# A change to a kernel

A Trainium2 kernel in Tile. Each change is traced through the code before it is run; then its result is given, and at the end why.

## The inputs

From the reference program:

~~~python
kernel_name = 'mk_seq_preln_d1_jaxref_r8_1b1e2f'
_drawn_inputs = setup_inputs
def setup_inputs(seed: int=0):
    np.random.seed(seed)
    _w = jnp.asarray
    def _L0_attn_setup():
        import jax, jax.numpy as jnp
        import numpy as np
        B, T, D = (2, 256, 128)
        H = 16
        HD = D // H
        key = jax.random.key(seed)
        ks = jax.random.split(key, 6)
        s = D ** (-0.5)
        x = jax.random.normal(ks[0], (B, T, D), dtype=jnp.float32)
        Wq = jax.random.normal(ks[1], (D, D), dtype=jnp.float32) * s
        Wk = jax.random.normal(ks[2], (D, D), dtype=jnp.float32) * s
        Wv = jax.random.normal(ks[3], (D, D), dtype=jnp.float32) * s
        Wo = jax.random.normal(ks[4], (D, D), dtype=jnp.float32) * s
        bo = jnp.zeros((D,), dtype=jnp.float32)
        return {'x': x, 'Wq': Wq, 'Wk': Wk, 'Wv': Wv, 'Wo': Wo, 'bo': bo}
    _L0_attn_in = _L0_attn_setup()
    def _L0_ffn_setup():
        import jax, jax.numpy as jnp
        import numpy as np
        TEMPERATURE = 1.0
        TOPK = 2
        key = jax.random.key(seed)
        ks = jax.random.split(key, 6)
        S, B, H, F, E = (256, 4, 128, 512, 8)
        x = jax.random.normal(ks[0], (S, B, H), dtype=jnp.float32)
        gate_w = jax.random.normal(ks[1], (E, H), dtype=jnp.float32) * (1.0 / np.sqrt(H))
        w1 = jax.random.normal(ks[2], (E, H, F), dtype=jnp.float32) * (1.0 / np.sqrt(H))
        b1 = jnp.zeros((E, F), dtype=jnp.float32)
        w2 = jax.random.normal(ks[3], (E, F, H), dtype=jnp.float32) * (1.0 / np.sqrt(F))
        b2 = jnp.zeros((E, H), dtype=jnp.float32)
        return {'x': x, 'gate_w': gate_w, 'w1': w1, 'b1': b1, 'w2': w2, 'b2': b2}
    _L0_ffn_in = _L0_ffn_setup()
    _d = {'L0_attn_x': _L0_attn_in['x'], 'L0_attn_Wq': _L0_attn_in['Wq'], 'L0_attn_Wk': _L0_attn_in['Wk'], 'L0_attn_Wv': _L0_attn_in['Wv'], 'L0_attn_Wo': _L0_attn_in['Wo'], 'L0_attn_bo': _L0_attn_in['bo'], 'L0_ffn_gate_w': _L0_ffn_in['gate_w'], 'L0_ffn_w1': _L0_ffn_in['w1'], 'L0_ffn_b1': _L0_ffn_in['b1'], 'L0_ffn_w2': _L0_ffn_in['w2'], 'L0_ffn_b2': _L0_ffn_in['b2']}
    _x0 = _d['L0_attn_x']
    _d['L0_attn_x'] = jax.random.normal(jax.random.fold_in(jax.random.key(seed), 1), (8, 512, 128), dtype=_x0.dtype)
    del _x0
    return _d
def setup_inputs(seed=0):
    import zlib
    import numpy as np
    out = dict(_drawn_inputs(seed))
    spreads = {'L0_attn_bo': (0.0, 0.1), 'L0_ffn_b1': (0.0, 0.274), 'L0_ffn_b2': (0.0, 0.1)}
    factors = {}
    for name, (base, spread) in spreads.items():
        noise = np.random.default_rng([zlib.crc32(name.encode()), seed]).standard_normal(out[name].shape)
        drawn = base * np.exp(spread * noise) if base else spread * noise
        out[name] = jnp.asarray(drawn.astype(out[name].dtype))
    for name, factor in factors.items():
        out[name] = (out[name] * factor).astype(out[name].dtype)
    return out
~~~

## The kernel

This version passes the check below. Parts that the changes do not touch are left out, as marked.

~~~python
from contextlib import ExitStack
import concourse.bass as bass
import concourse.tile as tile
from concourse import mybir
from concourse.bass import ts
from concourse.masks import make_identity
from concourse._compat import with_exitstack
F32 = mybir.dt.float32
I32 = mybir.dt.int32
BF16 = mybir.dt.bfloat16
AF = mybir.ActivationFunctionType
ALU = mybir.AluOpType
AX = mybir.AxisListType
PSUM = bass.MemoryType.PSUM
DRAM = bass.MemoryType.DRAM
P = 128
EPS = 1e-5
NEG = -1e30
BIG, SMALL = 2.0 ** 24, 2.0 ** -27
@with_exitstack
def preln_attn_moe(ctx: ExitStack, tc: tile.TileContext, x, wq, wk, wv, wo, bo,
                   gate_w, w1, b1, w2, b2, out):
    nc = tc.nc
    V = nc.vector
    B, T, D = x.shape
    E, _, F = w1.shape
    H, HD = 16, 8
    NT = T // P
    G, HG = 4, 4
    NP = H // 2
    FC = F // P
    SCALE = HD ** -0.5
    KS = 72
    KO = KS + 2
    LEVELS = ((96, 1, 4), (KO, 4, 4), (KO + 8, 16, 4), (KO + 10, 64, 2))
    LEAD = 0.55
    WARM = (40, 75, 4)
    XB = 3
    S_UNITS = (
# ... lines 40 to 43 left out
    T_UNITS = (
# ... lines 45 to 48 left out
    GROUPS = ((0, 1, 2, 3, 4, 5, 6), (7,))
    def tiles_of(n):
        return (2 * n * T + E * (P - 1)) // P
    def sure_tiles(n):
        return -(-(2 * n * T - E * (P - 1)) // P)
    STEPS = []
# ... lines 55 to 57 left out
        given = sum(m for j, _, m, _ in STEPS if j == k)
        STEPS.append((k, b, tiles_of(n) - given if last else sure_tiles(n) // 4 * 4 - given, last))
    MAXT = max(m for _, _, m, _ in STEPS)
    WROW = F + FC + D
    XROW = D + 2
    NTOK = max(len(g) for g in GROUPS) * T
    ROOM = (len(GROUPS[0]) * T + P, T)
    SPARE = E - 1
    const = ctx.enter_context(tc.tile_pool(name="const", bufs=1))
    work = ctx.enter_context(tc.tile_pool(name="work", bufs=2))
    small = ctx.enter_context(tc.tile_pool(name="small", bufs=2))
    dram = ctx.enter_context(tc.tile_pool(name="dram", bufs=2, space=DRAM))
    slots = ctx.enter_context(tc.tile_pool(name="slots", bufs=1, space=DRAM))
    ps_sc = ctx.enter_context(tc.tile_pool(name="ps_sc", bufs=4, space=PSUM))
    ps_mm = ctx.enter_context(tc.tile_pool(name="ps_mm", bufs=3, space=PSUM))
    ps_o = ctx.enter_context(tc.tile_pool(name="ps_o", bufs=1, space=PSUM))
    idle_bf = const.tile([P, 2 * P], BF16, tag="idlebf", name="idle_bf")
    V.memset(idle_bf, 0.0)
    def keep_warm(n, name):
        idle = ps_mm.tile([P, T], F32, tag="mm", name=f"idle_{name}")
        for _ in range(n):
            nc.tensor.matmul(
                idle[:, : 2 * P], lhsT=idle_bf[:, :P], rhs=idle_bf, start=True, stop=True
            )
    def load_x(b):
        t = const.tile([P, NT, D], F32, tag=f"x{b}", name=f"x_{b}")
        nc.sync.dma_start(out=t, in_=x[b].rearrange("(c p) d -> p c d", p=P))
        return t
    xt = {0: load_x(0)}
    def load_w(w, name):
        t = const.tile([P, D], F32, tag=name, name=name)
        nc.sync.dma_start(out=t, in_=w)
        return t
    wq_sb, wk_sb = load_w(wq, "wq_sb"), load_w(wk, "wk_sb")
    wv_sb, wo_sb = load_w(wv, "wv_sb"), load_w(wo, "wo_sb")
    bo_sb = const.tile([P, D], F32, tag="bo", name="bo_sb")
    nc.sync.dma_start(out=bo_sb, in_=bo.partition_broadcast(P))
    xt[1] = load_x(1)
    ident = const.tile([P, P], F32, tag="ident", name="ident")
    make_identity(nc, ident)
    ident_bf = const.tile([P, P], BF16, tag="identbf", name="ident_bf")
    nc.vector.tensor_copy(ident_bf, ident)
    mhalf = const.tile([P, NT], F32, tag="mhalf", name="mhalf")
    nc.gpsimd.memset(mhalf, -0.5)
    ones = const.tile([P, E], F32, tag="ones", name="ones")
    nc.vector.memset(ones, 1.0)
    rev = const.tile([P, NT, E], F32, tag="rev", name="rev")
    VC = HD + 1
    q2_buf, k2_buf, va_buf, pm_buf = [], [], [], []
    ones_bf = const.tile([P, P], BF16, tag="onesbf", name="ones_bf")
    nc.gpsimd.memset(ones_bf, 1.0)
    step = BIG / SMALL
    feature = []
    for s in range(2):
        f = const.tile([P, P], BF16, tag=f"feature{s}", name=f"feature_{s}")
        nc.gpsimd.memset(f, 0.0)
        feature.append(f)
    for k in range(2):
        nc.gpsimd.affine_select(
            out=feature[1], in_=feature[1], pattern=[[0, P]], compare_op=ALU.not_equal,
            fill=1.0, base=-(KS + k), channel_multiplier=1,
        )
    for row, size, radix in LEVELS:
        for digit in range(radix):
            of_k = 1.0 / step * step ** (digit - 1)
            of_q = -(BIG * step if digit == 0 else SMALL * step ** (2 - digit))
            for s, value in ((0, of_q), (1, of_k)):
                if digit == (radix - 1, 0)[s]:
                    continue
                f = feature[s].rearrange("p (n i) -> p n i", i=size)
                nc.gpsimd.affine_select(
                    out=f, in_=f, pattern=[[1, P // size], [0, size]],
                    compare_op=ALU.not_equal, fill=value, base=radix * row - digit,
                    channel_multiplier=-radix,
                )
    empty = const.tile([P, XROW], F32, tag="empty", name="empty")
    nc.gpsimd.memset(empty[:, :D], 0.0)
    nc.gpsimd.memset(empty[:, D : D + 1], -1.0)
    nc.gpsimd.memset(empty[:, D + 1 :], float(NTOK))
    def packed_buffers(k):
        q2 = const.tile([P, H, T], BF16, tag=f"q2{k}", name=f"q2{k}")
        k2 = const.tile([P, H, T], BF16, tag=f"k2{k}", name=f"k2{k}")
        for g in range(G):
            for s, t in enumerate((q2, k2)):
                (nc.vector if s == 0 else nc.gpsimd).tensor_copy(
                    t[64:, ts(g, HG)].rearrange("p h (t i) -> p (h t) i", i=P),
                    feature[s][64:].unsqueeze(1).to_broadcast([P - 64, HG * NT, P]),
                )
        q2_buf.append(q2)
        k2_buf.append(k2)
        va = const.tile([P, NT, H, VC], F32, tag=f"va{k}", name=f"va{k}")
        nc.gpsimd.memset(va[:, :, :, HD:], 1.0)
        va_buf.append(va)
        pm = const.tile([P, HG, 4, 4], F32, tag=f"pm{k}", name=f"pm{k}")
        nc.gpsimd.memset(pm, NEG)
        pm_buf.append(pm)
    packed_buffers(0)
    def mm_tile(name):
        return ps_mm.tile([P, T], F32, tag="mm", name=name)
    lower_bf = const.tile([P, P], BF16, tag="lowerbf", name="lower_bf")
    number = const.tile([P, MAXT, E], F32, tag="number", name="number")
    place_no = const.tile([P, MAXT], F32, tag="placeno", name="place_no")
    room = [const.tile([P, E + 1], F32, tag=f"room{k}", name=f"room{k}") for k in range(2)]
    token = const.tile([P, NT], F32, tag="token", name="token")
    gwT = const.tile([P, E], F32, tag="gwT", name="gwT")
    b1T = const.tile([P, E, FC], F32, tag="b1T", name="b1T")
    wrows = slots.tile([E, P, WROW], F32, tag="wrows", name="wrows")
    w2_sb = const.tile([P, FC * E * D], F32, tag="w2", name="w2_sb")
    xs, ys = [], []
    for k in range(2):
        n = E * ROOM[k] + SPARE * P
        xs.append(slots.tile([n, XROW], F32, tag=f"xs{k}", name=f"xs{k}"))
        ys.append(slots.tile([2 * NTOK + MAXT * P, D], F32, tag=f"ys{k}", name=f"ys{k}"))
    def setup():
# ... lines 172 to 195 left out
        gw_raw = const.tile([E, D], F32, tag="gwraw", name="gw_raw")
        nc.sync.dma_start(out=gw_raw, in_=gate_w)
        b1_raw = const.tile([E * FC, P], F32, tag="b1raw", name="b1_raw")
        nc.sync.dma_start(out=b1_raw, in_=b1.rearrange("e (c f) -> (e c) f", f=P))
        yield 0.4
        for dst, src, n in ((gwT, gw_raw, E), (b1T, b1_raw, E * FC)):
            pt = mm_tile(f"setup_{dst.name}")
            nc.tensor.transpose(pt[:, :n], src, ident[:n, :n])
            nc.vector.tensor_copy(
                dst if n == E else dst.rearrange("p e c -> p (e c)"), pt[:, :n]
            )
        pieces, after = [], []
# ... lines 208 to 215 left out
        for k, c0 in ((0, E * ROOM[0] // P), (1, 0)):
# ... lines 217 to 223 left out
        for n, (dst, src) in enumerate(pieces[:2] + after + pieces[2:]):
            yield 0.6 + 0.055 * n
            nc.sync.dma_start(out=dst, in_=src)
    def layernorm_T(src, name, t, each):
        stats = small.tile([P, NT, 6], F32, tag="stats", name=f"stats_{name}")
        mv = small.tile([P, NT, 2], F32, tag="mv", name=f"mv_{name}")
        for c in range(NT):
            nc.vector.bn_stats(stats[:, c, :], src[:, c, :])
            nc.vector.bn_aggr(mv[:, c, :], stats[:, c, :])
            yield t[0] + each * (c + 1)
        rstd = small.tile([P, NT], F32, tag="rstd", name=f"rstd_{name}")
        ve = small.tile([P, NT], F32, tag="ve", name=f"ve_{name}")
        nc.vector.tensor_scalar(ve, mv[:, :, 1], EPS, None, ALU.add)
        nc.gpsimd.tensor_tensor(rstd, ve, mhalf, ALU.pow)
        yield t[1]
        xn = work.tile(
            [P, NT, D if name[0] == "a" else XROW], F32, tag=f"xn{name[0]}", name=f"xn_{name}",
            bufs=1 if name[0] == "a" else XB,
        )
        for c in range(NT):
            nc.vector.tensor_scalar(
                xn[:, c, :D], src[:, c, :], mv[:, c, 0:1], rstd[:, c : c + 1],
                ALU.subtract, ALU.mult,
            )
            if c < NT - 1:
                yield t[1] + each * (c + 1)
        yield t[2]
        pt = mm_tile(f"xnTp_{name}")
        for c in range(NT):
            nc.tensor.transpose(pt[:, ts(c, P)], xn[:, c, :D], ident)
        xnT = work.tile([P, T], F32, tag=f"xnT{name[0]}", name=f"xnT_{name}", bufs=1)
        nc.scalar.copy(xnT, pt)
        return xn, xnT
    packed, shifted, attended, added = set(), set(), set(), set()
    def project():
        arranged = {}
        def arrange(k, groups):
            for s, w in enumerate((wq_sb, wk_sb)):
                t = const.tile([P, D], F32, tag=f"w{k}{s}", name=f"w_{k}_{s}")
                nc.scalar.copy(
                    t.rearrange("k (g d h) -> k g d h", g=groups, d=HD),
                    w.rearrange("k (g h d) -> k g d h", g=groups, d=HD),
                )
                arranged[k, s] = t
        arrange(0, G)
        keep_warm(WARM[0], "rows")
        for b in range(B):
# ... lines 271 to 278 left out
            pool, n = (slots, G) if b == 0 else (dram, 1)
            q_parts = pool.tile([n, 5, HD, H // n, T], BF16, tag=f"qparts{n}", name=f"qparts_{b}")
            k_parts = pool.tile([n, 3, HD, H // n, T], BF16, tag=f"kparts{n}", name=f"kparts_{b}")
# ... lines 282 to 284 left out
            def dense(s):
                pq[s] = mm_tile(f"pq_{b}_{s}")
                w = arranged[min(b, 1), s]
                nc.tensor.matmul(pq[s], lhsT=w, rhs=xnT, start=True, stop=True)
                part[s] = work.tile([P, 3, T], BF16, tag="part", name=f"part_{b}_{s}")
                nc.scalar.copy(part[s][:, 0, :], pq[s])
            def first_rest(s):
                rest[s] = work.tile([P, T], F32, tag="rest", name=f"rest_{b}_{s}")
                nc.vector.tensor_tensor(rest[s], pq[s], part[s][:, 0, :], ALU.subtract)
            def last_parts(s):
                nc.scalar.copy(part[s][:, 1, :], rest[s])
                (nc.vector if b == 0 else nc.gpsimd).tensor_tensor(
                    part[s][:, 2, :], rest[s], part[s][:, 1, :], ALU.subtract
                )
            queue = (nc.sync, nc.scalar if b == 0 else nc.sync)
            def to_dram(s, g):
                dst = (q_parts, k_parts)[s]
                rows = P // dst.shape[0]
                for m, at in ((3, 0), (2, 3))[: 2 - s]:
                    queue[s].dma_start(
                        out=dst[g, at : at + m].rearrange("c d h t -> (d h) c t"),
                        in_=part[s][ts(g, rows), 0:m, :],
                    )
            def pack(s, g):
                src = (q_parts, k_parts)[s]
                heads = H // src.shape[0]
                for r in range(3):
                    o = r if s == 0 else 0
                    place = (q2_buf, k2_buf)[s][b % 2][24 * r : 24 * r + 24, ts(g, heads)]
                    nc.sync.dma_start(
                        out=place,
                        in_=src[g, o : o + 3].rearrange("c d h t -> (c d) h t"),
                    )
# ... lines 318 to 330 left out
            else:
# ... lines 332 to 334 left out
                for g in range(G):
                    if g + 1 < G:
                        to_dram(0, g + 1)
                    for s in range(2):
                        pack(s, g)
                yield b - 1.18
            nc.gpsimd.tensor_tensor(
                xt[b], xt[b], bo_sb.unsqueeze(1).to_broadcast([P, NT, D]), ALU.add
            )
            assert b < 2 or (b - 2, G - 1, 2) in shifted
            yield b - 0.99
            assert b < 2 or (b - 2, G - 1) in attended
            if b > 0:
                pack(0, 0)
                pack(1, 0)
            if b > 1:
                nc.sync.dma_start(
                    out=q2_buf[b % 2][KS:KO].rearrange("p h (t i) -> p (h t) i", i=2 * P),
                    in_=idle_bf[:2].unsqueeze(1).to_broadcast([2, H * 2, 2 * P]),
                )
            packed.add(b)
# ... lines 356 to 367 left out
            if b == 0:
                keep_warm(WARM[1], "packed")
    def shifts():
        late = []
        def transposed(b, g, nh):
            pt = mm_tile(f"nmTp_{b}_{g}").bitcast(BF16)
            nc.tensor.transpose(
                pt[:32, :P], nh.rearrange("p l n u t -> p (l n u t)"), ident_bf
            )
            nmT = small.tile([32, P], BF16, tag="nmT", name=f"nmT_{b}_{g}")
            nc.scalar.copy(nmT, pt[:32, :P])
            late.append(lambda: rows(b, g, nmT))
        def rows(b, g, nmT):
            for l in range(2):
                (nc.scalar if b == 0 else nc.sync).dma_start(
                    out=q2_buf[b % 2][KS + l : KS + l + 1, HG * g : HG * g + HG],
                    in_=nmT[16 * l : 16 * l + 16],
                )
            shifted.add((b, g, 2))
        for b in range(B):
            for g in range(G):
                t0 = b - LEAD + g / G + (0.1 if b == 0 < g else 0.0)
                yield t0
                assert b in packed
                q2, k2 = q2_buf[b % 2], k2_buf[b % 2]
                pm = pm_buf[g % 2].rearrange("p (u n) t k -> p u n (t k)", u=2)
                for pr in range(2):
                    n = 2 * g + pr
                    for i, unit in enumerate(S_UNITS):
                        yield t0 + (3 * pr + i) / 24
                        for v, bank in enumerate(unit):
                            ps = ps_sc.tile(
# ... lines 400 to 428 left out
                nm = small.tile([P, 2, 2, NT], F32, tag="nm", name=f"nm_{b}_{g}")
                for odd in range(2):
                    nc.vector.tensor_reduce(
                        nm.rearrange("p u n (a o) -> p (u n) a o", o=2)[:, :, :, odd],
                        pm_buf[g % 2].rearrange("p h (o a) k -> p h o a k", o=2)[:, :, odd],
                        AX.X, ALU.max, negate=True,
                    )
                nh = small.tile([P, 2, 2, 2, NT], BF16, tag="nh", name=f"nh_{b}_{g}")
                nu = nm.rearrange("p u n t -> p n u t")
                V.tensor_copy(nh[:, 0], nu)
                V.tensor_tensor(nh[:, 1], nu, nh[:, 0], ALU.subtract)
                late.append(lambda b=b, g=g, nh=nh: transposed(b, g, nh))
        while late:
            late.pop(0)()
            yield B - LEAD + 0.05
    indirect = [None]
    def in_order(ins):
        if indirect[0] is not None:
            tc.add_manual_dep(
                ins.ins, indirect[0].ins.name,
                mybir.DependencyInfo(
                    mybir.DependencyClass.NoSync, mybir.DependencyReason.DATA
                ),
                reason="what GpSimd was given before goes first",
            )
        indirect[0] = ins
    def attend():
        products, late, on = [], [], {}
        po = ps_o.tile([P, T], F32, tag="po", name="po")
        V.memset(po, 0.0)
        def go_on():
            ready = late[:1]
            del late[:1]
            if products:
                products.pop(0)()
            for step in ready:
                step()
        def at_cols(pt, unit, u, at, W):
            v = u if len(unit) == 2 else 0
            return pt[:, v, at : at + W]
        def product(b, g, pts, unit, first, last):
            va = va_buf[b % 2]
            for j in sorted({j for bank in unit for _, j, _ in bank}):
                W = T - j * P
                for pr in range(2):
                    for bank in unit:
                        for u, i, at in bank:
                            if i != j:
                                continue
                            h = 2 * pr + u
                            nc.tensor.matmul(
                                po[32 * h : 32 * h + VC, j * P :],
                                lhsT=va[:, j, HG * g + h, :],
                                rhs=at_cols(pts[pr], unit, u, at, W),
                                start=(first and j == 0), stop=(last and j == 2),
                            )
            if last:
                ob = work.tile([P, T], F32, tag="ob", name=f"ob_{b}_{g}", bufs=1)
                nc.scalar.copy(ob, po)
                late.append(lambda: divide(b, ob, g))
                if g == G - 1:
                    added.add(b)
        def divide(b, ob, g):
            if g == 0:
                on[b] = work.tile([P, NT, D], F32, tag="on", name=f"on_{b}", bufs=1)
# ... lines 494 to 497 left out
            rd = small.tile([P, NT * HG], F32, tag="rd", name=f"rd_{b}_{g}")
# ... lines 499 to 509 left out
        def out_T(b):
            pt = mm_tile(f"oTp_{b}")
            for t in range(NT):
                nc.tensor.transpose(pt[:, ts(t, P)], on[b][:, t, :], ident)
            oT = work.tile([P, T], F32, tag="oT", name=f"oT_{b}", bufs=1)
            nc.scalar.copy(oT, pt)
            late.append(lambda: out_project(b, oT))
        def out_project(b, oT):
            pp = mm_tile(f"pp_{b}")
            for t in range(NT):
                nc.tensor.matmul(
                    pp[:, ts(t, P)], lhsT=oT[:, ts(t, P)], rhs=wo_sb, start=True,
                    stop=True,
                )
            nc.vector.tensor_tensor(
                xt[b], pp.rearrange("p (c d) -> p c d", c=NT), xt[b], ALU.add
            )
        for b in range(B):
            for g in range(G):
# ... lines 529 to 531 left out
                for i, unit in enumerate(T_UNITS):
                    pts = []
                    for pr in range(2):
                        yield b + g / G + (2 * i + pr + 0.5) / 24
                        n = 2 * g + pr
                        pt = work.tile(
                            [P, 2, T], F32, tag="pt", name=f"pt_{b}_{n}_{i}", bufs=6
                        )
                        for v, bank in enumerate(unit):
                            ps = ps_sc.tile(
                                [P, T], F32, tag="sc", name=f"st_{b}_{n}_{i}_{v}"
                            )
                            for u, j, at in bank:
# ... lines 545 to 549 left out
                                if j < NT - 1:
                                    nc.tensor.matmul(
                                        ps[:, at + P : at + T - j * P],
                                        lhsT=k2[:KO, h, k], rhs=q2[:KO, h, (j + 1) * P :],
                                        start=False, stop=True, skip_group_check=True,
                                    )
                            nc.scalar.activation(pt[:, v, :], ps, AF.Exp, scale=SCALE)
                        pts.append(pt)
                        go_on()
                    products.append(lambda b=b, g=g, pts=pts, unit=unit, i=i: product(
# ... lines 560 to 566 left out
    gate = const.tile([P, B, 2, NT], F32, tag="gate", name="gate")
    pick = const.tile([P, B, 2, NT * E], F32, tag="pick", name="pick")
    xn2, carry, slot, owner, begin = {}, {}, {}, {}, {}
    row_no, slot_no, given = {}, {}, {}
    scatters, gathers = {}, {0: [], 1: []}
    def route():
        for b in range(B):
# ... lines 574 to 576 left out
            step = 0.012 if b >= B - 2 else 0.018 if given_out else 0.025
            def soon(steps=1.0, step=step):
                now[0] += steps * step
                return now[0]
# ... lines 581 to 592 left out
            def t8(tag, dtype=F32):
                return small.tile([P, NT, E], dtype, tag=tag, name=f"{tag}_{b}", bufs=1)
            def t1(tag):
                return small.tile([P, NT], F32, tag=tag, name=f"{tag}_{b}", bufs=1)
            def wide(a):
                return a.unsqueeze(2).to_broadcast([P, NT, E])
# ... lines 599 to 637 left out
            before = small.tile([P, NT + 1, E], BF16, tag="before", name=f"before_{b}")
# ... lines 639 to 667 left out
            mine = small.tile([P, 2, NT * E], F32, tag="mine", name=f"mine_{b}", bufs=1)
# ... lines 669 to 674 left out
            place = small.tile([P, 2 * NT], F32, tag="place", name=f"place_{b}", bufs=1)
# ... lines 676 to 678 left out
            slot[b] = small.tile([P, 2 * NT], I32, tag="slot", name=f"slot_{b}", bufs=XB)
# ... lines 680 to 690 left out
    def dispatch(s, soon):
# ... lines 692 to 695 left out
        def row(tag, dtype=F32, n=E):
            return small.tile([P, n], dtype, tag=tag, name=f"{tag}_{s}", bufs=1)
        def kept(tag, shape, dtype):
            return const.tile(shape, dtype, tag=f"{tag}{s}", name=f"{tag}_{s}")
# ... lines 700 to 709 left out
        first = row("first")
# ... lines 711 to 728 left out
        past = small.tile([P, m, E], F32, tag="past", name=f"past_{s}", bufs=1)
# ... lines 730 to 752 left out
        if not last:
# ... lines 754 to 759 left out
            else:
                given[k] = const.tile([P, E], F32, tag=f"given{k}", name=f"given_{k}")
                V.tensor_copy(given[k], taken)
        if k == 0 and last:
            fill = small.tile([1, E], I32, tag="fill", name=f"fill_{s}", bufs=1)
# ... lines 765 to 782 left out
    def scatter(k, b, t):
        sent = scatters[b] = []
        for i in range(NT):
            for j in range(2):
                ins = nc.gpsimd.indirect_dma_start(
# ... lines 788 to 790 left out
                    ),
                    in_=xn2[b][:, i, :], in_offset=None,
                )
                in_order(ins)
# ... lines 795 to 810 left out
    def when(s, i):
        t0, pace = TILES_AT[s]
        return t0 + pace * i
    def experts():
        tiles = [(s, i) for s, step in enumerate(STEPS) for i in range(step[2])]
        wt, yo, at, xg, to, expert = {}, {}, {}, {}, {}, {}
        spare_k = k2_buf[0].rearrange("p h t -> p (h t)").bitcast(F32)
        HALF, XGS = H * T // 2 // WROW, H * T // 2 // (4 * XROW)
        WTS = 2 * HALF
        def w1_place(j):
            spare = (q2_buf[0], k2_buf[1])[j // HALF].rearrange("p h t -> p (h t)").bitcast(F32)
            return spare[:, ts(j % HALF, WROW)]
        fetched = [0, 0, 0]
        def quad(s, i):
            first = i - i % 4
            return first, min(4, STEPS[s][2] - first)
        def after(s, i):
            return when(s, quad(s, i)[0]) >= B
        def ahead(s, i):
            if not after(s, i):
                return 3
            late = [a for a in tiles if after(*a)].index((s, i))
            return min(WTS - 3, WTS // 2 - 2 + late)
        def behind(s, i):
            return 2 if after(s, i) else 1
        def fetch_to(n):
            while fetched[0] < min(n, len(tiles)):
# ... lines 838 to 851 left out
                else:
                    wt[s, i] = work.tile(
# ... lines 854 to 860 left out
        def second(s, i, hT):
            first, m = quad(s, i)
            if i == first:
                yo[s, first] = work.tile([P, 4, D], F32, tag="yo", name=f"yo_{s}_{i}")
# ... lines 865 to 874 left out
        def goals(s, i):
# ... lines 876 to 878 left out
            other = small.tile([P, 4], F32, tag="other", name=f"other_{s}_{i}")
# ... lines 880 to 883 left out
            goal = small.tile([P, 4], F32, tag="goal", name=f"goal_{s}_{i}")
# ... lines 885 to 888 left out
            if last:
                gap = small.tile([P, 4], F32, tag="gap", name=f"gap_{s}_{i}")
# ... lines 891 to 895 left out
            to[s, first] = small.tile([P, 4], I32, tag="to", name=f"to_{s}_{i}", bufs=3)
            V.tensor_copy(to[s, first][:, :m], goal[:, :m])
        def store(s, i):
            k, b, _, last = STEPS[s]
            first, m = quad(s, i)
            ins = nc.gpsimd.indirect_dma_start(
# ... lines 902 to 904 left out
                ),
                in_=yo[s, first][:, i - first, :], in_offset=None,
            )
            in_order(ins)
            for other in sent[k]:
                tc.declare_no_dep(
                    ins.ins, other, reason="every slot has its own row, or one nobody reads"
                )
            sent[k].append(ins.ins)
            if last and i == STEPS[s][2] - 1:
                tiled[k] = sent[k]
        def gather(s, i):
# ... lines 917 to 921 left out
            else:
                t = work.tile([P, 4, XROW], F32, tag="xg", name=f"xg_{s}_{i}")
# ... lines 924 to 929 left out
            for j in range(m):
# ... lines 931 to 934 left out
                for o in GROUPS[k]:
                    for other in scatters.get(o, ()):
# ... lines 937 to 940 left out
                        else:
                            tc.add_manual_dep(
# ... lines 943 to 949 left out
        def transposed(s, i):
            first, m = quad(s, i)
            _, found = nc.values_load_multi_w_load_instructions(
                begin[s][0:1, first : first + m], engines=[mybir.EngineType.PE],
                min_val=0, max_val=(E - 1) * D,
                skip_runtime_bounds_check_because="a count, and its maximum is clamped",
            )
            for j in range(m):
                at[s, first + j] = found[j]
            pt = mm_tile(f"xgTp_{s}_{i}")
            for j in range(m):
                nc.tensor.transpose(pt[:, ts(j, P)], xg[s, i][:, j, :D], ident)
            t = work.tile([P, T], F32, tag="xgT", name=f"xgT_{s}_{i}")
            nc.scalar.copy(t[:, : m * P], pt[:, : m * P])
            return t
        quads = [(s, i) for s, i in tiles if quad(s, i)[0] == i]
        turned = {}
        def loads():
            t = 0
            for s, i in quads:
                t = max(t, when(s, i + 1) - (0.22 if after(s, i) else 0.28))
                yield t
                while s not in row_no or STEPS[s][1] not in scattered:
                    t += 0.01
                    yield t
                gather(s, i)
        def turns():
            for s, i in quads:
                yield when(s, i + 1) - min(0.05, 1.3 * TILES_AT[s][1])
                turned[s, i] = transposed(s, i)
                yield when(s, i + 1) + 0.3 * TILES_AT[s][1]
                goals(s, i)
# ... lines 982 to 986 left out
        for n, (s, i) in enumerate(tiles):
            first, m = quad(s, i)
            yield when(s, i + 1)
            if after(s, i):
                ph = ps_sc.tile([P, T], F32, tag="sc", name=f"ph_{s}_{i}")
                hT = work.tile([P, 2, T], F32, tag="pt", name=f"hT_{s}_{i}", bufs=6)
                hT = hT[:, 0, :].rearrange("p (c t) -> p c t", c=FC)
            else:
                ph = mm_tile(f"ph_{s}_{i}")
                hT = work.tile([P, FC, P], F32, tag="hT", name=f"hT_{s}_{i}")
# ... lines 997 to 1019 left out
        for part in late:
# ... lines 1021 to 1024 left out
    def sums():
        t, done = 0, []
        def store(left):
            while len(done) > left:
                b, c, n = done.pop(0)
                nc.sync.dma_start(
                    out=out[b].rearrange("(c p) d -> p c d", p=P)[:, c : c + n],
                    in_=xt[b][:, c : c + n],
                )
        for k, group in enumerate(GROUPS):
# ... lines 1035 to 1038 left out
            def load(n):
# ... lines 1040 to 1043 left out
                for j in range(2):
# ... lines 1045 to 1050 left out
                    for other in tiled[k]:
                        tc.add_manual_dep(
# ... lines 1053 to 1079 left out
    TILES_AT = ((3.3, 0.24), (5.35, 0.12), (7.5, 0.055), (8.4, 0.03), (9.1, 0.03))
    ORDERED = {
# ... lines 1082 to 1094 left out
_INS = ['L0_attn_x', 'L0_attn_Wq', 'L0_attn_Wk', 'L0_attn_Wv', 'L0_attn_Wo', 'L0_attn_bo',
        'L0_ffn_gate_w', 'L0_ffn_w1', 'L0_ffn_b1', 'L0_ffn_w2', 'L0_ffn_b2']
_OUTS = [((8, 512, 128), 'float32')]
def kernel(**inputs):
# ... lines 1099 to 1105 left out
    for name in _INS:
        a = _np.ascontiguousarray(inputs[name])
        arrays[f"in_{name}_dram"] = a
        args.append(nc.dram_tensor(f"in_{name}_dram", a.shape, _mybir.dt.from_np(a.dtype), kind="ExternalInput").ap())
    for i, (shape, dtype) in enumerate(_OUTS):
        dt = _mybir.dt.from_np(_np.dtype(dtype))
        args.append(nc.dram_tensor(f"out_{i}_dram", shape, dt, kind="ExternalOutput").ap())
# ... lines 1113 to 1117 left out
~~~

## The check

Each version is built for the chip and then run in the instruction-level simulator with its race detector on. The run must end, and the outputs must be finite and agree with the reference within bounds. A version can fail by a data race, a semaphore race, a deadlock, NaN or inf, wrong values, a read of memory that it has not written, or a refusal by the build. The simulator fills memory that was never written with NaN and refuses most reads of bytes that still belong to an earlier tile. Tile gives a tile its slot at its first write; tiles of one tag take their slots in the order in which the code first writes them, while other ready work may be reordered; a deadlock over slots is found when the kernel is built.

## Change 1, to the kernel above

~~~diff
--- before.py
+++ after.py
@@ -32,7 +32,7 @@
     SCALE = HD ** -0.5
     KS = 72
     KO = KS + 2
-    LEVELS = ((96, 1, 4), (KO, 4, 4), (KO + 8, 16, 4), (KO + 10, 64, 2))
+    KF = KO + 11
     LEAD = 0.55
     WARM = (40, 75, 4)
     XB = 3
@@ -103,33 +103,49 @@
     nc.vector.memset(ones, 1.0)
     rev = const.tile([P, NT, E], F32, tag="rev", name="rev")
     VC = HD + 1
-    q2_buf, k2_buf, va_buf, pm_buf = [], [], [], []
+    q2_buf, k2_buf, va_buf, pm_buf, nh_buf = [], [], [], [], []
     ones_bf = const.tile([P, P], BF16, tag="onesbf", name="ones_bf")
     nc.gpsimd.memset(ones_bf, 1.0)
     step = BIG / SMALL
+    VALUES = ((-BIG * step, -SMALL * step, -SMALL, 0.0), (0.0, 1.0 / step, 1.0, step))
     feature = []
-    for s in range(2):
-        f = const.tile([P, P], BF16, tag=f"feature{s}", name=f"feature_{s}")
-        nc.gpsimd.memset(f, 0.0)
+    for s, eng in enumerate((nc.vector, nc.gpsimd)):
+        v = const.tile([P, 4], F32, tag=f"digit{s}", name=f"digit_{s}")
+        for digit in range(4):
+            nc.gpsimd.memset(v[:, digit : digit + 1], VALUES[s][digit])
+        f = const.tile([P, NT, P], BF16, tag=f"feature{s}", name=f"feature_{s}")
+        eng.tensor_tensor(
+            f[96:, 0, :].rearrange("p (n r) -> p n r", r=4),
+            ident[96:, 96:].unsqueeze(2).to_broadcast([32, 32, 4]),
+            v[96:].unsqueeze(1).to_broadcast([32, 32, 4]), ALU.mult,
+        )
+        low = slice(64, 96)
+        part = []
+        for size, n, c0 in ((4, 8, KO), (16, 2, KO + 8)):
+            t = const.tile([P, P], F32, tag=f"digits{s}{size}", name=f"digits_{s}_{size}")
+            eng.tensor_tensor(
+                t[low].rearrange("p (n r i) -> p n r i", n=n, r=4),
+                ident[low, c0 : c0 + n].unsqueeze(2).unsqueeze(3).to_broadcast([32, n, 4, size]),
+                v[low].unsqueeze(1).unsqueeze(3).to_broadcast([32, n, 4, size]), ALU.mult,
+            )
+            part.append(t)
+        eng.tensor_tensor(part[0][low], part[0][low], part[1][low], ALU.add)
+        two = (v[low, 0:4:3], v[low, 0:2])[s]
+        eng.tensor_tensor(
+            part[1][low].rearrange("p (r i) -> p r i", r=2),
+            ident[low, KF - 1 : KF].unsqueeze(2).to_broadcast([32, 2, 64]),
+            two.unsqueeze(2).to_broadcast([32, 2, 64]), ALU.mult,
+        )
+        if s == 1:
+            eng.tensor_scalar(
+                part[1][low], part[1][low], ident[low, KS : KS + 1],
+                ident[low, KS + 1 : KS + 2], ALU.add, ALU.add,
+            )
+        eng.tensor_tensor(
+            f[low], part[0][low].unsqueeze(1).to_broadcast([32, NT, P]),
+            part[1][low].unsqueeze(1).to_broadcast([32, NT, P]), ALU.add,
+        )
         feature.append(f)
-    for k in range(2):
-        nc.gpsimd.affine_select(
-            out=feature[1], in_=feature[1], pattern=[[0, P]], compare_op=ALU.not_equal,
-            fill=1.0, base=-(KS + k), channel_multiplier=1,
-        )
-    for row, size, radix in LEVELS:
-        for digit in range(radix):
-            of_k = 1.0 / step * step ** (digit - 1)
-            of_q = -(BIG * step if digit == 0 else SMALL * step ** (2 - digit))
-            for s, value in ((0, of_q), (1, of_k)):
-                if digit == (radix - 1, 0)[s]:
-                    continue
-                f = feature[s].rearrange("p (n i) -> p n i", i=size)
-                nc.gpsimd.affine_select(
-                    out=f, in_=f, pattern=[[1, P // size], [0, size]],
-                    compare_op=ALU.not_equal, fill=value, base=radix * row - digit,
-                    channel_multiplier=-radix,
-                )
     empty = const.tile([P, XROW], F32, tag="empty", name="empty")
     nc.gpsimd.memset(empty[:, :D], 0.0)
     nc.gpsimd.memset(empty[:, D : D + 1], -1.0)
@@ -137,12 +153,6 @@
     def packed_buffers(k):
         q2 = const.tile([P, H, T], BF16, tag=f"q2{k}", name=f"q2{k}")
         k2 = const.tile([P, H, T], BF16, tag=f"k2{k}", name=f"k2{k}")
-        for g in range(G):
-            for s, t in enumerate((q2, k2)):
-                (nc.vector if s == 0 else nc.gpsimd).tensor_copy(
-                    t[64:, ts(g, HG)].rearrange("p h (t i) -> p (h t) i", i=P),
-                    feature[s][64:].unsqueeze(1).to_broadcast([P - 64, HG * NT, P]),
-                )
         q2_buf.append(q2)
         k2_buf.append(k2)
         va = const.tile([P, NT, H, VC], F32, tag=f"va{k}", name=f"va{k}")
@@ -151,7 +161,35 @@
         pm = const.tile([P, HG, 4, 4], F32, tag=f"pm{k}", name=f"pm{k}")
         nc.gpsimd.memset(pm, NEG)
         pm_buf.append(pm)
+        nh = const.tile([P, P], BF16, tag=f"nh{k}", name=f"nh{k}")
+        nc.gpsimd.memset(nh, 0.0)
+        nh_buf.append(nh)
     packed_buffers(0)
+    def low_rows(k, queue):
+        for s, t in enumerate((q2_buf[k], k2_buf[k])):
+            queue.dma_start(
+                out=t[KS:96],
+                in_=feature[s][KS:96].rearrange("p c i -> p (c i)").unsqueeze(1).to_broadcast(
+                    [96 - KS, H, T]
+                ),
+            )
+    def high_rows(k, s, g, copy):
+        copy(
+            (q2_buf, k2_buf)[s][k][96:, ts(g, HG)].rearrange("p h (t i) -> p (h t) i", i=P),
+            feature[s][96:, 0:1, :].to_broadcast([32, HG * NT, P]),
+        )
+    last_exp = [None]
+    def in_turn(ins, paced=False):
+        tc.keep_in_program_order(ins)
+        if paced and last_exp[0] is not None:
+            tc.add_manual_dep(
+                ins.ins, last_exp[0].ins.name,
+                mybir.DependencyInfo(
+                    mybir.DependencyClass.Sync, mybir.DependencyReason.DATA
+                ),
+                reason="indirect transfers keep the pace of attention",
+            )
+        return ins
     def mm_tile(name):
         return ps_mm.tile([P, T], F32, tag="mm", name=name)
     lower_bf = const.tile([P, P], BF16, tag="lowerbf", name="lower_bf")
@@ -197,6 +235,12 @@
         nc.sync.dma_start(out=gw_raw, in_=gate_w)
         b1_raw = const.tile([E * FC, P], F32, tag="b1raw", name="b1_raw")
         nc.sync.dma_start(out=b1_raw, in_=b1.rearrange("e (c f) -> (e c) f", f=P))
+        yield -0.35
+        low_rows(1, nc.sync)
+        for g in range(G):
+            for s in range(2):
+                yield -0.3 + 0.06 * (2 * g + s)
+                high_rows(1, s, g, nc.scalar.copy)
         yield 0.4
         for dst, src, n in ((gwT, gw_raw, E), (b1T, b1_raw, E * FC)):
             pt = mm_tile(f"setup_{dst.name}")
@@ -225,6 +269,7 @@
             yield 0.6 + 0.055 * n
             nc.sync.dma_start(out=dst, in_=src)
     def layernorm_T(src, name, t, each):
+        by_vector = name in ("a0", f"f{B - 1}")
         stats = small.tile([P, NT, 6], F32, tag="stats", name=f"stats_{name}")
         mv = small.tile([P, NT, 2], F32, tag="mv", name=f"mv_{name}")
         for c in range(NT):
@@ -234,17 +279,19 @@
         rstd = small.tile([P, NT], F32, tag="rstd", name=f"rstd_{name}")
         ve = small.tile([P, NT], F32, tag="ve", name=f"ve_{name}")
         nc.vector.tensor_scalar(ve, mv[:, :, 1], EPS, None, ALU.add)
-        nc.gpsimd.tensor_tensor(rstd, ve, mhalf, ALU.pow)
+        in_turn(nc.gpsimd.tensor_tensor(rstd, ve, mhalf, ALU.pow))
         yield t[1]
         xn = work.tile(
             [P, NT, D if name[0] == "a" else XROW], F32, tag=f"xn{name[0]}", name=f"xn_{name}",
             bufs=1 if name[0] == "a" else XB,
         )
         for c in range(NT):
-            nc.vector.tensor_scalar(
+            ins = (nc.vector if by_vector else nc.gpsimd).tensor_scalar(
                 xn[:, c, :D], src[:, c, :], mv[:, c, 0:1], rstd[:, c : c + 1],
                 ALU.subtract, ALU.mult,
             )
+            if not by_vector:
+                in_turn(ins)
             if c < NT - 1:
                 yield t[1] + each * (c + 1)
         yield t[2]
@@ -266,6 +313,7 @@
                 )
                 arranged[k, s] = t
         arrange(0, G)
+        low_rows(0, nc.scalar)
         keep_warm(WARM[0], "rows")
         for b in range(B):
             yield b - 1.8
@@ -276,6 +324,9 @@
                 xt[b], f"a{b}", (b - 1.70, b - 1.50, b - 1.41), 0.025
             )
             yield b - 1.36
+            if b == 0:
+                for s, g in ((0, 0), (1, 0), (0, 1)):
+                    high_rows(0, s, g, V.tensor_copy)
             pool, n = (slots, G) if b == 0 else (dram, 1)
             q_parts = pool.tile([n, 5, HD, H // n, T], BF16, tag=f"qparts{n}", name=f"qparts_{b}")
             k_parts = pool.tile([n, 3, HD, H // n, T], BF16, tag=f"kparts{n}", name=f"kparts_{b}")
@@ -293,9 +344,11 @@
                 nc.vector.tensor_tensor(rest[s], pq[s], part[s][:, 0, :], ALU.subtract)
             def last_parts(s):
                 nc.scalar.copy(part[s][:, 1, :], rest[s])
-                (nc.vector if b == 0 else nc.gpsimd).tensor_tensor(
+                ins = (nc.vector if b == 0 else nc.gpsimd).tensor_tensor(
                     part[s][:, 2, :], rest[s], part[s][:, 1, :], ALU.subtract
                 )
+                if b > 0:
+                    in_turn(ins)
             queue = (nc.sync, nc.scalar if b == 0 else nc.sync)
             def to_dram(s, g):
                 dst = (q_parts, k_parts)[s]
@@ -338,20 +391,22 @@
                     for s in range(2):
                         pack(s, g)
                 yield b - 1.18
-            nc.gpsimd.tensor_tensor(
+                for s, g in ((1, 1), (0, 2), (1, 2), (0, 3)):
+                    high_rows(0, s, g, V.tensor_copy)
+            in_turn(nc.gpsimd.tensor_tensor(
                 xt[b], xt[b], bo_sb.unsqueeze(1).to_broadcast([P, NT, D]), ALU.add
-            )
+            ))
             assert b < 2 or (b - 2, G - 1, 2) in shifted
             yield b - 0.99
             assert b < 2 or (b - 2, G - 1) in attended
-            if b > 0:
-                pack(0, 0)
-                pack(1, 0)
             if b > 1:
                 nc.sync.dma_start(
                     out=q2_buf[b % 2][KS:KO].rearrange("p h (t i) -> p (h t) i", i=2 * P),
                     in_=idle_bf[:2].unsqueeze(1).to_broadcast([2, H * 2, 2 * P]),
                 )
+            if b > 0:
+                pack(0, 0)
+                pack(1, 0)
             packed.add(b)
             yield b - 0.85
             assert b < 2 or b - 2 in added
@@ -366,23 +421,24 @@
                 pv.rearrange("p (n d) -> p n d", d=HD),
             )
             if b == 0:
+                high_rows(0, 1, 3, nc.scalar.copy)
                 keep_warm(WARM[1], "packed")
     def shifts():
         late = []
         def transposed(b, g, nh):
             pt = mm_tile(f"nmTp_{b}_{g}").bitcast(BF16)
-            nc.tensor.transpose(
-                pt[:32, :P], nh.rearrange("p l n u t -> p (l n u t)"), ident_bf
-            )
+            nc.tensor.transpose(pt[:, :P], nh, ident_bf)
             nmT = small.tile([32, P], BF16, tag="nmT", name=f"nmT_{b}_{g}")
             nc.scalar.copy(nmT, pt[:32, :P])
             late.append(lambda: rows(b, g, nmT))
         def rows(b, g, nmT):
             for l in range(2):
-                (nc.scalar if b == 0 else nc.sync).dma_start(
+                ins = (nc.gpsimd if b == 0 else nc.sync).dma_start(
                     out=q2_buf[b % 2][KS + l : KS + l + 1, HG * g : HG * g + HG],
                     in_=nmT[16 * l : 16 * l + 16],
                 )
+                if b == 0:
+                    in_turn(ins)
             shifted.add((b, g, 2))
         for b in range(B):
             for g in range(G):
@@ -390,7 +446,7 @@
                 yield t0
                 assert b in packed
                 q2, k2 = q2_buf[b % 2], k2_buf[b % 2]
-                pm = pm_buf[g % 2].rearrange("p (u n) t k -> p u n (t k)", u=2)
+                pm = pm_buf[g % 2].rearrange("p (n u) t k -> p u n (t k)", u=2)
                 for pr in range(2):
                     n = 2 * g + pr
                     for i, unit in enumerate(S_UNITS):
@@ -426,32 +482,23 @@
                             keep_warm(WARM[2], f"{g}_{pr}_{i}")
                         if late:
                             late.pop(0)()
-                nm = small.tile([P, 2, 2, NT], F32, tag="nm", name=f"nm_{b}_{g}")
-                for odd in range(2):
-                    nc.vector.tensor_reduce(
-                        nm.rearrange("p u n (a o) -> p (u n) a o", o=2)[:, :, :, odd],
-                        pm_buf[g % 2].rearrange("p h (o a) k -> p h o a k", o=2)[:, :, odd],
-                        AX.X, ALU.max, negate=True,
-                    )
-                nh = small.tile([P, 2, 2, 2, NT], BF16, tag="nh", name=f"nh_{b}_{g}")
-                nu = nm.rearrange("p u n t -> p n u t")
-                V.tensor_copy(nh[:, 0], nu)
-                V.tensor_tensor(nh[:, 1], nu, nh[:, 0], ALU.subtract)
+                nm = small.tile([P, HG * NT], F32, tag="nm", name=f"nm_{b}_{g}")
+                nc.vector.tensor_reduce(
+                    nm, pm_buf[g % 2].rearrange("p h t k -> p (h t) k"), AX.X, ALU.max,
+                    negate=True,
+                )
+                nh = nh_buf[g % 2]
+                nm = nm.rearrange("p (h o a) -> p h o a", o=2, a=2)
+                hi, lo = (
+                    nh[:, ts(l, HG * NT)].rearrange("p (h a o) -> p h o a", a=2, o=2)
+                    for l in range(2)
+                )
+                in_turn(nc.gpsimd.tensor_copy(hi, nm))
+                in_turn(nc.gpsimd.tensor_tensor(lo, nm, hi, ALU.subtract))
                 late.append(lambda b=b, g=g, nh=nh: transposed(b, g, nh))
         while late:
             late.pop(0)()
             yield B - LEAD + 0.05
-    indirect = [None]
-    def in_order(ins):
-        if indirect[0] is not None:
-            tc.add_manual_dep(
-                ins.ins, indirect[0].ins.name,
-                mybir.DependencyInfo(
-                    mybir.DependencyClass.NoSync, mybir.DependencyReason.DATA
-                ),
-                reason="what GpSimd was given before goes first",
-            )
-        indirect[0] = ins
     def attend():
         products, late, on = [], [], {}
         po = ps_o.tile([P, T], F32, tag="po", name="po")
@@ -553,7 +600,7 @@
                                         lhsT=k2[:KO, h, k], rhs=q2[:KO, h, (j + 1) * P :],
                                         start=False, stop=True, skip_group_check=True,
                                     )
-                            nc.scalar.activation(pt[:, v, :], ps, AF.Exp, scale=SCALE)
+                            last_exp[0] = nc.scalar.activation(pt[:, v, :], ps, AF.Exp, scale=SCALE)
                         pts.append(pt)
                         go_on()
                     products.append(lambda b=b, g=g, pts=pts, unit=unit, i=i: product(
@@ -791,7 +838,7 @@
                     ),
                     in_=xn2[b][:, i, :], in_offset=None,
                 )
-                in_order(ins)
+                in_turn(ins, paced=True)
                 for other in sent + [a for o in GROUPS[k] if o < b for a in scatters[o]] + (
                     cleared if k == 0 else []
                 ):
@@ -905,7 +952,7 @@
                 ),
                 in_=yo[s, first][:, i - first, :], in_offset=None,
             )
-            in_order(ins)
+            in_turn(ins, paced=True)
             for other in sent[k]:
                 tc.declare_no_dep(
                     ins.ins, other, reason="every slot has its own row, or one nobody reads"
~~~

### Trace

1. Hunks in order.
   - `LEVELS` goes and `KF = KO + 11` (85) comes in.
   - `feature` becomes `[P, NT, P]` BF16, built from `ident` and digit tables `v` by products on Vector (s=0) and GpSimd (s=1). `nh_buf` is added.
   - `packed_buffers` loses its feature copies and gains `nh{k}`, zeroed.
   - New helpers are `low_rows`, `high_rows`, `last_exp` and `in_turn`.
   - `setup` fills buffers 1 and `project` fills buffers 0.
   - Layernorm's normalise moves to GpSimd except for `a0` and `f7`.
   - The row reset now precedes `pack(0,0)` and `pack(1,0)`.
   - `transposed` transposes the full `nh`. Shift rows for b=0 go through GpSimd DMA.
   - The `pm` view changes from `(u n)` to `(n u)`, and the `nm`/`nh` computation is rewritten.
   - `in_order` is replaced by `in_turn(..., paced=True)`.

2. Are the digit values the old ones? `step` = 2^51. Old q values: digit 0 is -BIG·step, digit 1 -SMALL·step, digit 2 -SMALL, digit 3 skipped (0). Old k values: digit 0 skipped, then 1/step, 1, step. `VALUES` holds exactly these. For radix 2, q needs (-BIG·step, 0): `v[low, 0:4:3]` takes digits 0 and 3. k needs (0, 1/step): `v[low, 0:2]`. All are powers of two inside bf16's exponent range, so the BF16 output is exact.

3. Do the positions match? The old select hit n = radix·(p-row)+digit.
   - Row 96+m, size 1: columns 4m+digit. New: `ident[96:, 96:]` is 1 at (m, n=m), and `(n r)` gives 4m+r, with 32·4 = 128 columns.
   - Size 4: row 74+m, columns 16m+4r+i. New: `ident[low, 74:82]`, n=8, 8·4·4 = 128.
   - Size 16: `ident[low, 82:84]`, 2·4·16 = 128.
   - Size 64: old row KO+10 = 84, new column `KF - 1` = 84, 2·64 = 128.
   - Rows 72 and 73 of k: `tensor_scalar` adds ident columns 72 and 73, giving 1 on those partitions alone.
   - Rows 85 to 95 are sums of zeros.
   The map is the same.

4. Are the operands of that build written and legal? `ident` comes from `make_identity` above and `v` is memset on 128 partitions. `part[0]` and `part[1]` are written and read on partitions 64 to 95 only. `part[1]` is rewritten after the add into `part[0]` has read it, a same-buffer dependency that Tile tracks. Inputs of each Vector op start in one quadrant (64 or 96). Nothing is in PSUM, so GpSimd is allowed. The products have at most three free dims.

5. Does any reader of `feature` touch its unwritten part (rows 0 to 63, and rows 96+ with c>0)? `low_rows` reads `[72:96]` over all c, written by the `f[low]` add for every NT. `high_rows` reads `[96:, 0:1, :]`, written by the first product. Shapes: 24×16×512 from a 512-wide row repeated 16 times, and 32×16×128 from one block. A DMA source may repeat by the Trainium skill's DMA page, and the destination names each element once.

6. Are q2 and k2 wholly written? `pack` covers rows 24r to 24r+23, so 0 to 71. `low_rows` covers 72 to 95 and `high_rows` 96 to 127. Dropping the old writes to rows 64 to 71 loses nothing once `pack` has run.
   - Buffer 0: (0,0),(1,0),(0,1), then (1,1),(0,2),(1,2),(0,3), then (1,3), which is all eight. The middle four sit beside `yield b - 1.18` in the branch that walks all G, used for b=0.
   - The last, (1,3), comes after `packed.add(0)`. Can group 3 be read before it? `shifts` reaches b=0, g=3 at -0.55+0.75+0.1 = 0.3, and `attend` at 0.75. The copy is emitted after `yield b - 0.85`; partly left-out lines sit between, but the printed times leave a wide margin.

7. Buffer 1: `setup` runs `low_rows(1)` at -0.35 and `high_rows` from -0.30 to 0.12. The first reader is `shifts` b=1 at 0.45. Must the buffers exist by -0.35? The call to `packed_buffers(1)` is in left-out lines. `pm_buf[1]` is needed at b=0, g=1 near -0.2, which bounds it only roughly, so no fault is shown. `pack` for b=1 at 0.01 writes other rows.

8. Could zeros land over shift rows? `low_rows(0, nc.scalar)` precedes the b loop, and the GpSimd shift DMA to row 72 comes later. It is a tracked write after write, so a completion wait separates the different queues. For b>1, the reset on 72:74 and the packs on 0:72 are disjoint; swapping them is harmless. Both follow the `attended` assertion.

9. Head and tile order of the shifts. Old `nh` column: 16l + 4(2n+u) + t, with t=2a+o taken from pm slot 2o+a. New `pm` puts (n,u) at h=2n+u. `nm` column is 4h+2o+a, viewed `(h o a)`. The destination view `(h a o)` writes 16l+4h+2a+o. For h=0, destination 1 (a=0, o=1) takes slot 2, as before; for h=3, destination 14 (a=1, o=0) takes slot 13, pm slot 1 of head 3, as before. The fill lines of `pm` are partly left out but keep the `p u n (t k)` view.

10. Is persistent `nh_buf[g % 2]` overwritten before its transpose is emitted? The transpose of g is queued in `late` and popped once per unit in g+1. The pacing `(3 * pr + i) / 24` implies three units per pair, six pops, against two entries (transpose, rows). It is therefore emitted before g+2 writes the same buffer; the tracked read-then-write dependency closes it. Across batches, g=3 then g=0 use different buffers. `while late` drains the last.

11. Full transpose: `nh` columns 32 to 127 are 0.0 from the memset, so no NaN enters. Output is `pt[:, :P]` in BF16, 256 bytes of one bank, an even unit-step run matching the skill's PSUM rule for 2-byte transposes. `nmT` copies 32 rows. `ident_bf` is finite.

12. GpSimd work: `xn`, `mv`, `rstd`, `nm` and `hi` are SBUF. The two pointer scalars are both F32. `lo` reads `hi` on the same partitions, with Tile's dependency. The b=0 shift DMA is BF16 to BF16, with 16×128 = 4×512 elements.

13. Does `in_turn` make a cycle? A paced transfer depends on `last_exp[0]`, an activation already traced, so the edge points backward. `keep_in_program_order` also adds backward edges. Backward edges alone do not close a loop. Removing `in_order` removes NoSync edges only. The scatters and the stores, each declared independent among themselves, were and remain on GpSimd. Other uses of `in_order` in the left-out part of `gather` or `load` cannot be judged.

14. Space: new const bytes per partition are 2·768 (features), 4·512 (digits), 2·16, and 2·256 (`nh`), about 4.1 KB. The full total cannot be formed from the printed lines. PSUM stays at 4+3+1 = 8 banks.

15. Forecast: no fault follows from the printed lines. The riskiest access is the reuse of `nh_buf[g % 2]` across deferred transposes, closed by the pops within g+1. Next is the late `high_rows(0, 1, 3)`, closed by its emission time ahead of 0.3. Residual risk lies in the left-out lines and the builder's new ordering call.

Verdict before the run: it passes the check (chance of passing: 80 in 100).

### Result

The version passed the check. It also gave the right result on a Trainium2 chip.

## Why change 1 passed

A near version read memory that it had not written, or went out of bounds:

~~~text
RuntimeError: Attempt to read data for sbuf tensor q20_140 (id: 29) accessed memory that's partially uninitialized
~~~

From that version to this one:

~~~diff
--- before.py
+++ after.py
@@ -169,7 +169,7 @@
         for s, t in enumerate((q2_buf[k], k2_buf[k])):
             queue.dma_start(
-                out=t[KS:KF],
-                in_=feature[s][KS:KF].rearrange("p c i -> p (c i)").unsqueeze(1).to_broadcast(
-                    [KF - KS, H, T]
+                out=t[KS:96],
+                in_=feature[s][KS:96].rearrange("p c i -> p (c i)").unsqueeze(1).to_broadcast(
+                    [96 - KS, H, T]
                 ),
             )
~~~

The easiest break was the padding between the features. The digit features end at row 84 (`KF = KO + 11` = 85), and the next feature rows start at 96. The old per-group `tensor_copy` filled `t[64:]` in one piece. Its replacement splits the work:
- `pack` writes rows 0 to 71.
- `low_rows` writes `t[KS:96]`, rows 72 to 95.
- `high_rows` writes rows 96 to 127.

Together they cover all 128 partitions. The source of rows 85 to 95 is itself written: `f[low]` covers 64 to 95, and in rows 85 to 95 every term is an `ident` zero, either alone or times a finite value.

The near version stopped the DMA at `KF`, so rows 85 to 95 (11 partitions) of `q2_buf` and `k2_buf` had no writer. Its message names `q20_140`, the tile tagged `q20`, as "partially uninitialized", which fits that hole. The reading instruction is not named. Likely it is a score matmul in the left-out part of `shifts` that spans the partitions up to the features at 96 and above; the printed matmul in `attend` reads only `[:KO]`.

The deciding rule is the check's own: an operand that a plain matmul reads must be written on every partition it spans, even where the value would be only padding. If the reader is such a matmul, on a chip the near version would multiply leftover bytes there (not run).

The trace in hindsight. Step 6 decided it: 0 to 71, 72 to 95 and 96 to 127 leave no gap. Steps 3 and 5 support it by showing that the source rows 85 to 95 are written and zero. Step 15 ranks the reuse of `nh_buf[g % 2]` as riskiest and does not single out the 85 to 95 padding, where the near version broke. Step 7 rested on the left-out call of `packed_buffers(1)`, step 9 on the left-out `pm` fill lines, step 10 on a unit count inferred from the pacing, and step 13 on unseen uses of `in_order`. The pass settles the build-side doubts, namely the ordering call, space and undefined names, and the chip result supports the values.

To carry over. When one fill of a padded operand is split into several writers by row range, add up the ranges over every partition a reader spans, including padding rows between the last feature and the next block, and check that the source of those rows is written too.
